# A change to a kernel

A Trainium2 kernel in raw Bass. Each change is traced through the code before it is run; then its result is given, and at the end why.

## The inputs

From the reference program:

~~~python
kernel_name = 'mk_macaron_d2_jaxref_r4_a55e92'
~~~

The reference program's inputs, by name, type and shape:

~~~text
L0_attn_x: float32 [8, 1024, 256]
L0_attn_W_qkv: float32 [256, 768]
L0_attn_W_o: float32 [256, 256]
L0_ffn_W_r: float32 [256, 256]
L0_ffn_W_k: float32 [256, 256]
L0_ffn_W_v: float32 [256, 256]
L0_ffn_mu_r: float32 [256]
L0_ffn_mu_k: float32 [256]
L1_attn_Wq: float32 [256, 256]
L1_attn_Wk: float32 [256, 256]
L1_attn_Wv: float32 [256, 256]
L1_attn_Wo: float32 [256, 256]
L1_ffn_W: float32 [256, 256]
L1_ffn_Wp: float32 [64, 256]
L1_ffn_bp: float32 [64]
L1_ffn_sim: float32 [64, 4]
L1_ffn_temp: float32 [1]
L1_ffn_Wd0: float32 [1, 256]
L1_ffn_Wu0: float32 [256, 1]
L1_ffn_Wd1: float32 [2, 256]
L1_ffn_Wu1: float32 [256, 2]
L1_ffn_Wd2: float32 [4, 256]
L1_ffn_Wu2: float32 [256, 4]
L1_ffn_Wd3: float32 [8, 256]
L1_ffn_Wu3: float32 [256, 8]
~~~

## The kernel

This version passes the check below. Parts that the changes do not touch are left out, as marked.

~~~python
import math
from contextlib import ExitStack
import numpy as np
import concourse.bass as bass
from concourse import mybir
F32 = mybir.dt.float32
F32R = mybir.dt.float32r
I32 = mybir.dt.int32
BF16 = mybir.dt.bfloat16
ALU = mybir.AluOpType
ACT = mybir.ActivationFunctionType
AX = mybir.AxisListType.X
P = 128
B, T, D = 8, 1024, 256
NB = B
H, DK = 16, 16
NT = T // P
KT = D // P
NP2 = NT // 2
CH = 512
NC = T // CH
G = 4
NG = H // G
HP = 32
PROJ = 64
RANKS = (1, 2, 4, 8)
NR = sum(RANKS)
NE = len(RANKS)
# ... lines 29 to 37 left out
def rope_table():
    inv = (1.0 / np.float32(10000.0) ** (np.arange(0, DK, 2, dtype=np.float32) / np.float32(DK))).astype(np.float32)
    freqs = np.outer(np.arange(T, dtype=np.float32), inv).astype(np.float32)
    emb = np.concatenate([freqs, freqs], -1)
    cos, sin = np.cos(emb), np.sin(emb)
    return np.stack([cos[:, 0::2].T, cos[:, 1::2].T, -sin[:, 0::2].T, sin[:, 1::2].T], axis=1).astype(np.float32)
def macaron(nc, a, out):
    ctx = ExitStack()
    with ctx:
        def sb(name, shape, dt=F32):
            return ctx.enter_context(nc.sbuf_tensor(name, shape, dt))
        def sem(name):
            return ctx.enter_context(nc.semaphore(name))
# ... lines 51 to 57 stand in the diff
        mu = sb("mu", [P, 2, 2, KT])
        bpb = sb("bpb", [P, PROJ])
        bsb = sb("bsb", [P, NE])
        first = sb("first", [P, NE])
        ident = sb("ident", [P, P])
        identb = sb("identb", [P, P], BF16)
# ... lines 64 to 70 stand in the diff
        vpad = sb("vpad", [P, NT, H, HP])
        stq = [sb(f"stq{i}", [P, G, T], F32R)[:] for i in range(2)]
        stk = [sb(f"stk{i}", [P, G, T], F32R)[:] for i in range(2)]
        stats = sb("stats", [P, NT, 6])
        mv = sb("mv", [P, NT, 2])
        varep = sb("varep", [P, NT])
        rstd = sb("rstd", [P, NT])
        ntmp = sb("ntmp", [P, 2 * H])
        small = sb("small", [P, 16, NT * NE])
        mhalf = sb("mhalf", [P, NE])
        mxa = sb("mxa", [P, 2, G * NT])
        mxb = sb("mxb", [P, 2, G * NT // 2])
# ... lines 83 to 85 left out
        with nc.sbuf_tensor("arena", [P, 74 * KB], F32) as arena:
            pass
        sb("under_third", [P, 32 * KB])
        third = [sb(n, [P, G, T], F32R)[:] for n in ("stq2", "stk2")]
        sb("over_third", [P, 10 * KB])
        def ar(at, *shape):
            n = math.prod(shape)
            v = arena[:, at * KB:at * KB + n]
            names = "abcd"[:len(shape)]
            return v.rearrange(f"p ({' '.join(names)}) -> p {' '.join(names)}", **dict(zip(names[1:], shape[1:]))) if len(shape) > 1 else v
        xm = [ar(0, KT, T), ar(8, KT, T)]
        kact = ar(16, KT, T)
        th = ar(24, NT, D)
        prod = ar(32, 2, 2, D)
        xns = [ar(at, NT, D) for at in (64, 64, 40, 64, 64, 32)]
# ... lines 101 to 111 stand in the diff
        pexp = ar(8, NPX, 2, CH)
        rhi = ar(32, 2, 2, CH)
        rlo = ar(40, 2, 2, CH)
        ra = ar(48, 2, 2, CH)
        rb = ar(56, 2, 2, CH)
        ytok = ar(64, NT, D)
        stq.append(third[0])
        stk.append(third[1])
        yT1 = ar(8, KT, T)
        ypv = ar(0, 2, CH)
        yrec = ar(4, NC, G, G)
        projb = ar(0, NT, PROJ)
# ... lines 124 to 130 left out
        rsim = ar(22, 16, NE)
        rbp = ar(23, P)
        kmean = ar(24, KT, H)
        ones = ar(25, P)
        bank = [ctx.enter_context(nc.psum_tensor(f"bank{i}", [P, 2 * CH], F32)) for i in range(4)]
        def ps(i, n=1):
            return bank[i // 2][:, (i % 2) * CH:(i % 2) * CH + n * CH]
        mm = nc.tensor.matmul
        w_in, w_mem, w_pool, w_norm = sem("w_in"), sem("w_mem"), sem("w_pool"), sem("w_norm")
        w_tr, w_cp, w_dve, w_act, w_ps2 = sem("w_tr"), sem("w_cp"), sem("w_dve"), sem("w_act"), sem("w_ps2")
        rope_d = nc.inline_tensor(rope_table(), name="rope_table").ap()
# ... lines 142 to 148 stand in the diff
                n = 0
                def load(dst, src):
# ... lines 151 to 163 stand in the diff
                    load(rawd[r0:r0 + r], a[f"L1_ffn_Wd{e}"])
                    for j in range(4):
                        load(rawu[:, :, j, r0:r0 + r], a[f"L1_ffn_Wu{e}"].rearrange("(k p) r -> p k r", p=P))
                    r0 += r
                for m, w in enumerate((a["L0_ffn_mu_k"], a["L0_ffn_mu_r"])):
                    load(mu[:, m, 0, :], w.rearrange("(k p) -> p k", p=P))
                load(bpb[:], a["L1_ffn_bp"].partition_broadcast(P))
                load(rsim[0:PROJ, 0], a["L1_ffn_sim"])
                load(rsim[0:PROJ, 1, 0:1], a["L1_ffn_temp"].partition_broadcast(PROJ))
                load(rsim[0:PROJ, 2, 0:1], a["L1_ffn_bp"].rearrange("(p o) -> p o", o=1))
# ... lines 174 to 193 stand in the diff
                select(ident[:], ALU.not_equal, 1.0, 0, [[-1, P]], 1).then_inc(w_pool, 1)
# ... lines 195 to 206 stand in the diff
                nc.gpsimd.tensor_tensor(rsim[0:PROJ, 5], rsim[0:PROJ, 5], mhalf[0:PROJ, 0:NE], ALU.pow).then_inc(w_norm, 1)
# ... lines 208 to 214 stand in the diff
                            src = raw[:, m, o, k * P:(k + 1) * P]
                            last = nc.tensor.transpose(ps(m)[:, k * D + o * P:k * D + (o + 1) * P], src, ident[:])
                    last.then_inc(w_tr, 1)
                for k in range(KT):
                    nc.tensor.transpose(ps(7)[:, k * PROJ:(k + 1) * PROJ], rawp[0:PROJ, k * P:(k + 1) * P],
                                        ident[0:PROJ, 0:PROJ])
                    nc.tensor.transpose(ps(7)[:, 128 + 16 * k:144 + 16 * k], rawd[0:16, k * P:(k + 1) * P],
                                        ident[0:16, 0:16])
                    last = nc.tensor.transpose(ps(7)[:, 160 + k * P:160 + (k + 1) * P],
                                               rawu[:, k].rearrange("p j r -> p (j r)"), ident[:])
# ... lines 225 to 233 left out
                mm(ps(2)[0:PROJ, 0:NE], ones[0:PROJ, 0:PROJ], rsim[0:PROJ, 3], start=True, stop=True).then_inc(w_ps2, 1)
# ... lines 235 to 237 left out
                mm(ps(4)[:, 0:NE], rbp[0:PROJ, :], rsim[0:PROJ, 6], start=True, stop=True).then_inc(w_ps2, 1)
# ... lines 239 to 243 left out
            def _(dve):
                dve.wait_ge(w_in, 16 * NLOAD)
                nc.vector.tensor_scalar(mu[:, :, 1, :], mu[:, :, 0, :], -1.0, 1.0, ALU.mult, ALU.add).then_inc(w_dve, 1)
                nc.vector.tensor_scalar(rsim[0:PROJ, 4, 1:2], rsim[0:PROJ, 1, 0:1], math.log(1.0 / 0.01), None,
                                        ALU.min).then_inc(w_dve, 1)
                nc.vector.tensor_tensor(rsim[0:PROJ, 3], rsim[0:PROJ, 0], rsim[0:PROJ, 0], ALU.mult).then_inc(w_dve, 1)
# ... lines 250 to 261 left out
                nc.vector.tensor_copy(wup[:], ps(7)[:, 160:160 + D])
                dve.wait_ge(w_tr, 9)
                nc.vector.tensor_copy(wo1[:].rearrange("p k c -> p (k c)"), ps(0))
                dve.wait_ge(w_ps2, 1)
                nc.vector.tensor_copy(rsim[0:PROJ, 5], ps(2)[0:PROJ, 0:NE]).then_inc(w_dve, 1)
                dve.wait_ge(w_act, 1)
                dve.wait_ge(w_norm, 2)
                nc.vector.scalar_tensor_tensor(out=rsim[0:PROJ, 7], in0=rsim[0:PROJ, 0], scalar=rsim[0:PROJ, 4, 0:1],
# ... lines 270 to 276 stand in the diff
                nc.vector.tensor_copy(bsb[:], ps(4)[:, 0:NE])
                wk = wqkv[:, :, D:2 * D].rearrange("p k (h d) -> p k h d", h=H)
                for k in range(KT):
                    nc.vector.reduce_sum(kmean[:, k], wk[:, k], AX).then_inc(w_dve, 1)
                dve.wait_ge(w_dve, 9)
                for k in range(KT):
                    nc.vector.scalar_tensor_tensor(out=wk[:, k], in0=kmean[:, k].unsqueeze(2).broadcast_to([P, H, DK]),
                                                   scalar=-1.0 / DK, in1=wk[:, k], op0=ALU.mult, op1=ALU.add)
                for s in (*stq[:2], *stk[:2]):
                    nc.vector.memset(s[MROW:P].bitcast(F32), 0.0).then_inc(w_dve, 1)
                dve.wait_ge(w_dve, 13)
                for s in stk[:2]:
                    nc.vector.memset(s[MROW:MROW + 2].bitcast(F32), 1.0)
# ... lines 290 to 296 stand in the diff
        max_in = [s[f"mrow{i}"] for i in range(NST)]
        halves_out = [s["halves0"], s["halves1"]]
        x_in = [s["x_in0"], s["x_in1"]]
        with nc.Fori(0, NB) as it:
            with nc.Block() as block:
                nsteps = [0]
                def rsqrt(y, v, tmp):
# ... lines 304 to 313 left out
                def ln_dve(n, c):
                    if n:
                        nc.vector.wait_ge(s["x_upd"], NP2 * (n - 1) + 2 * c + 2)
# ... lines 317 to 325 left out
                    nc.vector.tensor_scalar(varep[:, ts], mv[:, ts, 1], EPS, None, ALU.add).then_inc(s["ln_vareps"], 1)
                    nc.vector.wait_ge(s["ln_vareps"], NC * n + c + 1)
                    rsqrt(rstd[:, ts], varep[:, ts], ntmp[:, 0:4])
                    for t in range(4 * c, 4 * c + 4):
                        nc.vector.tensor_scalar(xns[n][:, t], x[:, t], mv[:, t, 0:1], rstd[:, t:t + 1], ALU.subtract,
                                                ALU.mult).then_inc(s["xn_done"], 1)
# ... lines 332 to 339 left out
                def ln_act(n, c):
                    for k in range(KT):
                        nc.scalar.wait_ge(s["xT_ps"], 4 * n + 2 * c + k + 1)
                        nc.scalar.copy(xnT[:, k, PAD + CH * c:PAD + CH * (c + 1)], ps(2 * c + k)).then_inc(s["xT"], 1)
# ... lines 344 to 347 left out
                def ffn_pool(f, n):
                    for c in range(NC):
                        xT_ready(nc.gpsimd, n, c)
                        for k in range(KT):
                            nc.gpsimd.tensor_scalar(xm[1][:, k, c * CH:(c + 1) * CH],
                                                    xnT[:, k, PAD - 1 + c * CH:PAD - 1 + (c + 1) * CH], mu[:, 1, 1, k:k + 1],
                                                    zcol[:], ALU.mult, ALU.add).then_inc(s["mix_r"], 1)
                def ffn_dve(f, n):
                    for c in range(NC):
                        for m in range(2):
                            for k in range(KT):
                                nc.vector.wait_ge(s[("mix_k", "mix_r")[m]], 4 * f + 2 * c + k + 1)
                                nc.vector.scalar_tensor_tensor(out=xm[m][:, k, c * CH:(c + 1) * CH],
                                                               in0=xnT[:, k, PAD + c * CH:PAD + (c + 1) * CH],
                                                               scalar=mu[:, m, 0, k:k + 1], in1=xm[m][:, k, c * CH:(c + 1) * CH],
                                                               op0=ALU.mult, op1=ALU.add).then_inc(s["mix"], 1)
                    for p in range(NP2):
                        nc.vector.wait_ge(s["th_done"], NP2 * f + p + 1)
                        nc.vector.wait_ge(s["o_ps"], NP2 * f + p + 1)
                        nc.vector.scalar_tensor_tensor(out=prod[:, p % 2].rearrange("p t c -> p (t c)"),
                                                       in0=th[:, 2 * p:2 * p + 2].rearrange("p t c -> p (t c)"), scalar=1.0, in1=ps(4 + p),
                                                       op0=ALU.add, op1=ALU.mult).then_inc(s["prod_done"], 1)
                        nc.vector.wait_ge(s["prod_done"], NP2 * f + p + 1)
                        xv = x[:, 2 * p:2 * p + 2]
                        nc.vector.scalar_tensor_tensor(out=xv, in0=prod[:, p % 2], scalar=0.25, in1=xv, op0=ALU.mult,
                                                       op1=ALU.add).then_inc(s["x_upd"], 1)
# ... lines 374 to 398 left out
                def ffn_act(f, n):
                    for c in range(NC):
# ... lines 401 to 405 left out
                        for m in range(KT):
                            nc.scalar.wait_ge(s["kT_ps"], 4 * f + 2 * c + m + 1)
                            nc.scalar.activation(kact[:, m, c * CH:(c + 1) * CH], ps(4 + 2 * c + m), ACT.Relu).then_inc(s["relu_done"], 1)
# ... lines 409 to 412 left out
                        for p in (2 * c, 2 * c + 1):
                            nc.scalar.wait_ge(s["r_ps"], NP2 * f + p + 1)
                            nc.scalar.activation(th[:, 2 * p:2 * p + 2].rearrange("p t c -> p (t c)"), ps(p), ACT.Tanh,
                                                 scale=0.5).then_inc(s["th_done"], 1)
                def lin_pe():
                    for c in range(NC):
                        ln_pe(1, c)
                        xT_ready(nc.tensor, 1, c)
                        for m in range(KT):
                            for k in range(KT):
                                last = mm(ps(4 + 2 * c + m), wqkv[:, k, m * P:(m + 1) * P],
                                          xnT[:, k, PAD + c * CH:PAD + (c + 1) * CH], start=k == 0, stop=k == KT - 1)
# ... lines 425 to 482 stand in the diff
                            ready(2 * p + i)
                            for g in range(kn):
                                last = mm(ps(b0 + p)[:, i * D:(i + 1) * D], yt[:, g, (2 * p + i) * P:(2 * p + i + 1) * P], w[:, g],
                                          start=g == 0, stop=g == kn - 1)
                        last.then_inc(s["oproj_ps"], 1)
                def attn_out_dve(n, ln, b0):
                    for p in range(NP2):
                        nc.vector.wait_ge(s["oproj_ps"], NP2 * n + p + 1)
                        xv = x[:, 2 * p:2 * p + 2]
                        nc.vector.tensor_tensor(xv, xv, ps(b0 + p).rearrange("p (t c) -> p t c", t=2), ALU.add).then_inc(s["x_upd"], 1)
                        if p % 2:
                            ln_dve(ln, p // 2)
                def lin_act():
                    for c in range(NC):
                        ln_act(1, c)
                        for m in range(KT):
                            nc.scalar.wait_ge(s["q_ps"], 2 * c + m + 1)
                            nc.scalar.copy(qT[:, m, c * CH:(c + 1) * CH], ps(4 + 2 * c + m)).then_inc(s["qT_done"], 1)
                    for p in range(NP2):
                        nc.scalar.wait_ge(s["kv_ps"], p + 1)
                        if p >= 2:
# ... lines 504 to 527 stand in the diff
                        nc.vector.reduce_sum(kvar[:, p % 2].rearrange("p t h -> p (t h)"),
                                             ksq[:, p % 2].rearrange("p t (h d) -> p (t h) d", h=H), AX).then_inc(s["kvar_done"], 1)
                        nc.vector.wait_ge(s["kvar_done"], p + 1)
                        v = kvar[:, p % 2].rearrange("p t h -> p (t h)")
# ... lines 532 to 558 stand in the diff
                        if t % 4 == 0:
                            ln_pe(n, t // 4)
                        xT_ready(nc.tensor, n, t // 4)
                        for k in range(KT):
                            last = mm(ps(4 + t // 4)[:, (t % 4) * RS:(t % 4) * RS + RW], xnT[:, k, tok(t)], wroute[:, k],
                                      start=k == 0, stop=k == KT - 1)
                        if t % 4 == 3:
                            last.then_inc(s["rt_ps"], 1)
                    for t in range(NT):
                        for k in range(KT):
                            mm(ps(t // 2)[:, (t % 2) * D:(t % 2 + 1) * D], xnT[:, k, tok(t)], wf1[:, k], start=k == 0 and t % 2 == 0,
# ... lines 570 to 575 left out
                    for t in range(NT):
                        last = mm(ps(t // 2)[:, (t % 2) * D:(t % 2 + 1) * D], dgT[0:NR, t], wup[0:NR], start=False, stop=True,
                                  skip_group_check=True)
                        if t % 2:
                            last.then_inc(s["base_ps"], 1)
                def exp_act(g, n):
# ... lines 582 to 588 left out
                    nc.scalar.copy(dgT[0:NR].rearrange("p q c -> p (q c)"), ps(6, 2)[0:NR, :]).then_inc(s["dgT_done"], 1)
                RSTEPS = 18
                def exp_dve(g, n):
# ... lines 592 to 636 left out
                    for p in range(NP2):
                        nc.vector.wait_ge(s["base_ps"], NP2 * g + p + 1)
                        xv = x[:, 2 * p:2 * p + 2]
                        nc.vector.scalar_tensor_tensor(out=xv, in0=ps(p).rearrange("p (t c) -> p t c", t=2), scalar=0.5, in1=xv,
                                                       op0=ALU.mult, op1=ALU.add).then_inc(s["x_upd"], 1)
# ... lines 642 to 649 left out
                PER = 3
# ... lines 651 to 653 left out
                EARLY = 9
                def spread(g, i):
                    at = PER * i + (EARLY if g == 0 else 0)
# ... lines 657 to 680 left out
                def ring_free(*unit):
                    if ring[unit] >= RB:
                        nc.tensor.wait_ge(s["ring_used"], ring[unit] - RB + 1)
                def ring_filled(*unit):
                    nc.vector.wait_ge(s["ring_full"], ring[unit] + 1)
                def sm_sync():
                    sp = nc.sync
                    sp.wait_ge(s["x_upd"], 4 * NP2)
                    sp.dma_start(ropet[:].rearrange("p a t -> p (a t)"),
                                 rope_d.rearrange("i a t -> i (a t)").unsqueeze(1).broadcast_to([DK // 2, H, 4 * T])).then_inc(s["rope_in"], 16)
                    for u in range(2 * NC):
# ... lines 692 to 694 left out
                        sp.wait_ge(s["rope_hi"], u + 1)
                        sp.dma_start(dst[0].rearrange("o r t -> r o t")[:, :, cs], rhi[:, u % 2]).then_inc(halves_out[u % 2], 16)
                        sp.wait_ge(s["rope_lo"], u + 1)
                        sp.dma_start(dst[1].rearrange("o r t -> r o t")[:, :, cs], rlo[:, u % 2]).then_inc(halves_out[u % 2], 16)
                    for i in range(2):
                        sp.wait_ge(halves_out[i], 16 * 2 * NC)
                    for g in range(NG):
                        b = g % NST
                        if g == NST - 1:
                            sp.wait_ge(s["third_rows"], 3)
                        if g >= NST:
                            max_rows(g - NST)
                            max_rows(g - NST + 1)
                            sp.wait_ge(s["t_ps"], NTU * (g - NST + 1))
                            sp.wait_ge(max_in[b], 32 * (g // NST))
                        sp.dma_start(stq[b][MROW:MROW + 2].bitcast(F32).rearrange("p h t -> p (h t)"), zero_d).then_inc(stack_in[b], 16)
                        def rows(dram, half, n):
                            v = dram.rearrange("s o (i h) t -> (s o i) (h t)", h=H)
                            return v[DK * half:DK * (half + n), G * T * g:G * T * (g + 1)]
                        for st, r, src in ((stq[b], 0, rows(q_d, 0, 2)), (stq[b], 2, rows(q_d, 0, 2)), (stk[b], 0, rows(k_d, 0, 2)),
                                           (stk[b], 2, rows(k_d, 1, 1)), (stk[b], 3, rows(k_d, 0, 1))):
                            n = src.shape[0]
                            sp.dma_start(st[DK * r:DK * r + n].bitcast(F32).rearrange("p h t -> p (h t)"), src).then_inc(stack_in[b], 16)
                    for g in range(NG - NST + 1, NG):
                        max_rows(g)
                def max_rows(g):
                    nc.sync.wait_ge(s["ring_used"], ring["m", g, 0] + 1)
# ... lines 722 to 724 left out
                def sm_pe():
                    for c in range(NC):
                        ln_pe(4, c)
                        xT_ready(nc.tensor, 4, c)
                        for qk, w in enumerate((wq1, wk1)):
                            u = 2 * c + qk
                            if u >= 2:
                                nc.tensor.wait_ge(s["rope_ab"], 3 * (u - 1))
# ... lines 733 to 736 left out
                            last.then_inc(s["qk_ps"], 1)
                    for p in range(NP2):
# ... lines 739 to 741 left out
                        last.then_inc(s["v1_ps"], 1)
                    def score(g, i):
# ... lines 744 to 753 left out
                        last.then_inc(s["ring_full"], 1)
                    def max_transpose(g):
                        nc.tensor.wait_ge(s["mx_comb"], g + 1)
                        ring_free("m", g, 0)
                        nc.tensor.transpose(ring_bank("m", g, 0)[0:G * NT, 0:P], mxa[:, g % 2], ident[:]).then_inc(s["ring_full"], 1)
# ... lines 759 to 770 left out
                    def values(g, i):
# ... lines 772 to 780 left out
                        for j in range(G):
                            last = mm(ps(4)[HP * j:HP * (j + 1), CH - n:CH], vpad[:, kb, G * g + j], pexp[:, (u - 1 + j // 2) % NPX, j % 2, 0:n],
                                      start=kb == 0, stop=kb == 4 * c + 3, tile_position=(0, HP * j))
                        last.then_inc(s["pv_done"], 1)
                    def y_transpose(g, c):
                        yu = NC * g + c
                        nc.tensor.wait_ge(s["ypv_done"], yu + 1)
                        ring_free("y", g, c)
                        for b in range(4):
                            last = nc.tensor.transpose(ring_bank("y", g, c)[:, b * P:(b + 1) * P], ypv[:, yu % 2, b * P:(b + 1) * P], ident[:])
                        last.then_inc(s["ring_full"], 1)
                    for i in range(NSU):
# ... lines 793 to 798 stand in the diff
                    for u in range(NTU * NG + 2):
                        g, i = divmod(u, NTU)
                        if u + 1 < NTU * NG:
                            tscore(*divmod(u + 1, NTU))
                        if g + 1 < NG:
                            for k in spread(g, i)[:2]:
                                score(g + 1, k)
                        if u % 2 and u >= 3:
                            values(*divmod(u - 2, NTU))
                        if g + 1 < NG:
# ... lines 809 to 817 left out
                    nc.tensor.wait_ge(s["exp_done"], NTU * NG)
                    for c in range(NC):
                        nc.tensor.wait_ge(s["ring_used"], ring["y", NG - 1, c] + 1)
# ... lines 821 to 827 left out
                def sm_dve():
                    nc.vector.wait_ge(s["rope_in"], 16)
                    def low_half(u):
                        nc.vector.wait_ge(s["rope_hi"], u + 1)
                        if u >= 2:
                            nc.vector.wait_ge(halves_out[u % 2], 32 * (u // 2))
                        nc.vector.tensor_tensor(rlo[:, u % 2].bitcast(F32R), ra[:, u % 2], rhi[:, u % 2], ALU.subtract).then_inc(s["rope_lo"], 1)
                    for u in range(2 * NC):
                        c = u // 2
                        cs = slice(c * CH, (c + 1) * CH)
                        nc.vector.wait_ge(s["qk_ps"], u + 1)
                        if u >= 2:
                            low_half(u - 2)
                            nc.vector.wait_ge(s["rope_lo"], u - 1)
                        src = ps(4 + 2 * (u % 2), 2).rearrange("p (o c) -> p o c", o=2)
                        nc.vector.tensor_tensor(ra[:, u % 2], src, ropet[:, 0:2, cs], ALU.mult).then_inc(s["rope_ab"], 1)
                        for o in range(2):
                            nc.vector.tensor_tensor(rb[:, u % 2, o], src[:, 1 - o], ropet[:, 2 + o, cs], ALU.mult).then_inc(s["rope_ab"], 1)
                    for u in (2 * NC - 2, 2 * NC - 1):
                        low_half(u)
                    def maxima(g, i):
# ... lines 849 to 851 left out
                        nc.vector.reduce_max(dst, ring_bank("s", g, i)[:, 0:k1 - k0], AX).then_inc(s["ring_used"], 1)
                    def combine(g):
                        nc.vector.wait_ge(s["ring_used"], ring["s", g, NSU - 1] + 1)
                        late = mxa[:, g % 2].rearrange("p (h q) -> p h q", h=G)[:, :, NT // 2:NT]
                        nc.vector.tensor_tensor(late, late, mxb[:, g % 2].rearrange("p (h q) -> p h q", h=G), ALU.max).then_inc(s["mx_comb"], 1)
                    def negate(g):
# ... lines 858 to 861 left out
                        nc.vector.tensor_scalar(mhi[:, g % 2], mt, -1.0, None, ALU.mult).then_inc(s["m_hl"], 1)
                        nc.vector.wait_ge(s["m_hl"], g + 1)
                        nc.vector.scalar_tensor_tensor(out=mlo[:, g % 2], in0=mt, scalar=-1.0,
                                                       in1=mhi[:, g % 2].bitcast(F32), op0=ALU.mult,
                                                       op1=ALU.subtract).then_inc(s["ring_used"], 1)
                    def finish(g, c):
# ... lines 868 to 870 left out
                        nc.vector.reciprocal(yrec[:, yu % 2], yt[:, :, :, DK]).then_inc(s["y_rec"], 1)
                        nc.vector.wait_ge(s["y_rec"], yu + 1)
                        nc.vector.tensor_tensor(ytok[:, 4 * c:4 * c + 4, G * DK * g:G * DK * (g + 1)].rearrange("p b (j d) -> p b j d", j=G),
                                                yt[:, :, :, 0:DK], yrec[:, yu % 2].unsqueeze(3).broadcast_to([P, 4, G, DK]),
                                                ALU.mult).then_inc(s["ring_used"], 1)
# ... lines 876 to 896 left out
                def sums_out(g, c):
                    nc.scalar.wait_ge(s["pv_done"], (NTU * g + (8 if c == 0 else NTU)) // 2)
                    if NC * g + c >= 2:
                        nc.scalar.wait_ge(s["ring_full"], ring["y", g - 1, c] + 1)
                    nc.scalar.copy(ypv[:, c], ps(4)).then_inc(s["ypv_done"], 1)
                def sm_act():
                    for c in range(NC):
                        ln_act(4, c)
                    for u in range(2 * NC):
                        nc.scalar.wait_ge(s["rope_r"], u + 1)
                        if u >= 2:
                            nc.scalar.wait_ge(halves_out[u % 2], 32 * (u // 2))
                        nc.scalar.copy(rhi[:, u % 2].bitcast(F32R), ra[:, u % 2]).then_inc(s["rope_hi"], 1)
                    for p in range(NP2):
                        nc.scalar.wait_ge(s["v1_ps"], p + 1)
                        nc.scalar.copy(vpad[:, 2 * p:2 * p + 2, :, 0:DK],
                                       ps(p).rearrange("p (t h d) -> p t h d", t=2, h=H)).then_inc(s["v1_done"], 1)
                    for g in range(NG):
                        for i, (c, kb, hp) in enumerate(tunits):
# ... lines 916 to 920 left out
                            nc.scalar.activation(pexp[:, u % NPX, :, 0:n], ps(2 * (u % 2), 2).rearrange("p (j c) -> p j c", j=2)[:, :, 0:n],
                                                 ACT.Exp, scale=DK ** -0.5).then_inc(s["exp_done"], 1)
# ... lines 923 to 926 left out
                    for c in range(NC):
                        for k in range(KT):
                            nc.scalar.wait_ge(s["yT1_ps"], 2 * c + k + 1)
                            nc.scalar.copy(yT1[:, k, c * CH:(c + 1) * CH], ps(2 + k)).then_inc(s["yT1_done"], 1)
                def sm_pool():
                    for u in range(2 * NC):
                        c, qk = u // 2, u % 2
                        nc.gpsimd.wait_ge(s["rope_ab"], 3 * (u + 1))
                        nc.gpsimd.tensor_tensor(ra[:, u % 2], ra[:, u % 2], rb[:, u % 2], ALU.add).then_inc(s["rope_r"], 1)
                    nc.gpsimd.wait_ge(s["rope_lo"], 2 * NC)
                    for h in halves_out:
                        nc.gpsimd.wait_ge(h, 16 * 2 * NC)
                    for st in (stq[2], stk[2]):
                        nc.gpsimd.memset(st[MROW:P].bitcast(F32), 0.0).then_inc(s["third_rows"], 1)
                    nc.gpsimd.wait_ge(s["third_rows"], 2)
                    nc.gpsimd.memset(stk[2][MROW:MROW + 2].bitcast(F32), 1.0).then_inc(s["third_rows"], 1)
                    for g in range(NG):
                        for i in DIAG:
# ... lines 945 to 947 left out
                            nc.gpsimd.affine_select(out=v, in_=v, compare_op=ALU.is_ge, fill=0.0, base=0, pattern=[[0, 2], [1, P]],
                                                    channel_multiplier=-1).then_inc(s["causal_done"], 1)
# ... lines 950 to 952 left out
                def _(sp):
                    for c in range(NC):
                        sp.dma_start(x[:, 4 * c:4 * c + 4], chunk(a["L0_attn_x"], c)).then_inc(x_in[c], 16)
                    sm_sync()
                    for c in range(NC):
                        sp.wait_ge(s["x_upd"], 5 * NP2 + 2 * c + 2)
                        sp.dma_start(chunk(out, c), x[:, 4 * c:4 * c + 4]).then_inc(s["x_out"], 16)
                    sp.wait_ge(s["x_out"], 16 * NC)
# ... lines 961 to 1011 left out
~~~

## The check

Each version is built for the chip and then run in the instruction-level simulator with its race detector on. The run must end, and the outputs must be finite and agree with the reference within bounds. A version can fail by a data race, a semaphore race, a deadlock, NaN or inf, wrong values, a read of memory that it has not written, or a refusal by the build. The simulator fills memory that was never written with NaN and refuses most reads of bytes that still belong to an earlier tile.

## Change 1, to the kernel above

~~~diff
--- before.py
+++ after.py
@@ -51,7 +51,7 @@
         wr0, wk0, wv0, wq1, wk1, wv1, wf1 = (
             sb(n, [P, KT, D]) for n in ("wr0", "wk0", "wv0", "wq1", "wk1", "wv1", "wf1"))
         wqkv = sb("wqkv", [P, KT, 3 * D])
-        wo0 = sb("wo0", [P, NG, D])
+        wo0 = sb("wo0", [P, KT, D])
         wo1 = sb("wo1", [P, KT, D])
         wroute = sb("wroute", [P, KT, RW])
         wup = sb("wup", [P, D])
@@ -64,7 +64,8 @@
         maskneg = sb("maskneg", [P, P], BF16)
         mask01 = sb("mask01", [P, P])
         hmask = sb("hmask", [P, H // KT])
-        smask = sb("smask", [P, H // KT, HP])
+        pmask = sb("pmask", [P, 2])
+        bdmask = sb("bdmask", [P, H // KT, DK])
         zcol = sb("zcol", [P, 1])
         x = sb("x", [P, NT, D])
         xnT = sb("xnT", [P, KT, PAD + T])
@@ -101,11 +102,11 @@
         qT = ar(0, KT, T)
         khT = ar(8, KT, T)
         kh = ar(16, NT, D)
-        qbd = ar(24, 2, H, P)
-        scm = ar(40, G, CH)
+        qbd = ar(24, KT, 2, T)
+        scm = [ar(40, G, CH), ar(64, G, CH)]
         ksq = ar(48, 2, 2, D)
-        ssb = ar(52, 2, NG, P)
-        yT = ar(56, NG, T)
+        ssb = ar(52, 2, KT, P)
+        yT = ar(54, KT, T)
         kvar = ar(72, 2, 2, H)
         krs = ar(73, 2, 2, H)
         ropet = ar(0, 4, T)
@@ -142,7 +143,7 @@
         q_d = nc.dram_tensor("q_halves", (2, 2, P, T), F32).ap()
         k_d = nc.dram_tensor("k_halves", (2, 2, P, T), F32).ap()
         zero_d = nc.inline_tensor(np.zeros((2, G * T), np.float32), name="zero_rows").ap()
-        NLOAD = 8 + 1 + G + 1 + NE * 5 + 2 + 1 + 3
+        NLOAD = 8 + 1 + 1 + 1 + NE * 5 + 2 + 1 + 3
         with nc.allow_non_contiguous_dma(reason="small weights, once"), nc.Block() as block:
             @block.sync
             def _(sp):
@@ -151,13 +152,12 @@
                     nonlocal n
                     sp.dma_start(dst, src).then_inc(w_in, 16)
                     n += 1
-                sp.wait_ge(w_mem, 3)
+                sp.wait_ge(w_mem, 2)
                 for i, w in enumerate((a["L0_ffn_W_r"], a["L0_ffn_W_k"], a["L0_ffn_W_v"], a["L1_attn_Wq"], a["L1_attn_Wk"],
                                        a["L1_attn_Wv"], a["L1_ffn_W"], a["L1_attn_Wo"])):
                     load(raw[:, i], w.rearrange("(k p) c -> p k c", p=P))
                 load(wqkv[:], a["L0_attn_W_qkv"].rearrange("(k p) c -> p k c", p=P))
-                for j in range(G):
-                    load(wo0[HP * j:HP * j + DK], a["L0_attn_W_o"].rearrange("(g j d) o -> j d g o", g=NG, j=G)[j])
+                load(wo0[:], a["L0_attn_W_o"].rearrange("(k p) c -> p k c", p=P))
                 load(rawp[0:PROJ], a["L1_ffn_Wp"])
                 r0 = 0
                 for e, r in enumerate(RANKS):
@@ -174,20 +174,17 @@
                 assert n == NLOAD, n
             @block.gpsimd
             def _(pool):
-                nc.gpsimd.memset(wo0[:], 0.0).then_inc(w_mem, 1)
                 nc.gpsimd.memset(rawu[:], 0.0).then_inc(w_mem, 1)
                 nc.gpsimd.memset(rawd[:], 0.0).then_inc(w_mem, 1)
-                for t, v in ((ident, 0.0), (identb, 0.0), (maskneg, 0.0), (mask01, 1.0), (hmask, 1.0), (smask, 0.0),
-                             (ones, 1.0)):
+                for t, v in ((ident, 0.0), (identb, 0.0), (maskneg, 0.0), (mask01, 1.0), (hmask, 1.0), (ones, 1.0)):
                     nc.gpsimd.memset(t[:], v).then_inc(w_pool, 1)
                 nc.gpsimd.memset(xnT[:, :, 0:PAD], 0.0)
                 nc.gpsimd.memset(zcol[:], 0.0)
-                nc.gpsimd.memset(vpad[:], 1.0)
+                nc.gpsimd.memset(vpad[:], 0.0)
                 nc.gpsimd.memset(mhalf[:], -0.5)
                 for e in range(NE):
                     nc.gpsimd.memset(first[:, e:e + 1], float(NE - e))
-                pool.wait_ge(w_pool, 7)
-                nc.gpsimd.memset(smask[:, :, 0:DK], 1.0).then_inc(w_pool, 1)
+                pool.wait_ge(w_pool, 6)
                 def select(t, op, fill, base, pattern, cm):
                     return nc.gpsimd.affine_select(out=t, in_=t, compare_op=op, fill=fill, base=base,
                                                    pattern=pattern, channel_multiplier=cm)
@@ -195,12 +192,9 @@
                 select(identb[:], ALU.not_equal, 1.0, 0, [[-1, P]], 1).then_inc(w_pool, 1)
                 select(maskneg[:], ALU.is_ge, MASKED, 0, [[-1, P]], 1).then_inc(w_pool, 1)
                 select(mask01[:], ALU.is_ge, 0.0, 0, [[1, P]], -1).then_inc(w_pool, 1)
-                pool.wait_ge(w_pool, 8)
-                for t, pat in ((hmask[:], [[-DK, H // KT]]), (smask[:], [[-DK, H // KT], [0, HP]])):
-                    neg = [[-s, c] for s, c in pat]
-                    select(t, ALU.is_ge, 0.0, 0, pat, 1).then_inc(w_pool, 1)
-                    pool.wait_ge(w_pool, 13 if t is not None and len(pat) == 1 else 15)
-                    select(t, ALU.is_ge, 0.0, DK - 1, neg, -1).then_inc(w_pool, 1)
+                select(hmask[:], ALU.is_ge, 0.0, 0, [[-DK, H // KT]], 1).then_inc(w_pool, 1)
+                pool.wait_ge(w_pool, 11)
+                select(hmask[:], ALU.is_ge, 0.0, DK - 1, [[DK, H // KT]], -1).then_inc(w_pool, 1)
                 pool.wait_ge(w_dve, 4)
                 nc.gpsimd.tensor_scalar(rsim[0:PROJ, 5], rsim[0:PROJ, 5], 1e-24, None, ALU.max).then_inc(w_norm, 1)
                 pool.wait_ge(w_norm, 1)
@@ -208,7 +202,7 @@
             @block.tensor
             def _(pe):
                 pe.wait_ge(w_in, 16 * NLOAD)
-                pe.wait_ge(w_pool, 9)
+                pe.wait_ge(w_pool, 7)
                 for m in range(7):
                     for k in range(KT):
                         for o in range(KT):
@@ -270,7 +264,9 @@
                                                in1=rsim[0:PROJ, 5], op0=ALU.mult, op1=ALU.mult).then_inc(w_dve, 1)
                 dve.wait_ge(w_dve, 5)
                 nc.vector.tensor_copy(rsim[0:PROJ, 6], rsim[0:PROJ, 7]).then_inc(w_dve, 1)
-                dve.wait_ge(w_pool, 7)
+                dve.wait_ge(w_pool, 12)
+                nc.vector.reduce_sum(pmask[:], hmask[:].rearrange("p (i a) -> p a i", a=2), AX)
+                nc.vector.tensor_copy(bdmask[:], hmask[:].unsqueeze(2).broadcast_to([P, H // KT, DK]))
                 nc.vector.tensor_scalar(rbp[0:PROJ, :], ones[0:PROJ, :], rsim[0:PROJ, 2, 0:1], None, ALU.mult).then_inc(w_dve, 1)
                 dve.wait_ge(w_ps2, 2)
                 nc.vector.tensor_copy(wroute[:, :, PROJ + NR:RW], ps(3)[:, 0:16].rearrange("p (k c) -> p k c", k=KT)[:, :, 0:NE])
@@ -290,7 +286,7 @@
         names = ("x_in0 x_in1 x_out ln_stats ln_aggr ln_vareps newton xn_done xT_ps xT mix_k mix_r mix kT_ps relu_done kact_done r_ps th_done o_ps "
                  "prod_done x_upd q_ps qT_done qbd_done kv_ps ksq_done v_done kvar_done kvar_eps kh_done khT_ps khT_done "
                  "sc_ps sc_masked y_ps yT_done st_ps state_done oproj_ps rt_ps rt_step rt_act dgT_ps dgT_done base_ps "
-                 "rope_in qk_ps rope_ab rope_r rope_hi rope_lo halves0 halves1 stack0 stack1 stack2 third_rows v1_ps v1_done ring_full ring_used mx_comb "
+                 "lin_zero sm_one k_done v_scaled sc_copied sc_sel rope_in qk_ps rope_ab rope_r rope_hi rope_lo halves0 halves1 stack0 stack1 stack2 third_rows v1_ps v1_done ring_full ring_used mx_comb "
                  "m_hl mrow0 mrow1 mrow2 t_ps exp_done causal_done pv_done ypv_done y_rec yT1_ps yT1_done").split()
         s = {n: sem(n) for n in names}
         stack_in = [s[f"stack{i}"] for i in range(NST)]
@@ -425,58 +421,69 @@
                             last.then_inc(s["q_ps"], 1)
                     for p in range(NP2):
                         if p >= 2:
-                            nc.tensor.wait_ge(s["kh_done"], p - 1)
-                            nc.tensor.wait_ge(s["v_done"], p - 1)
+                            nc.tensor.wait_ge(s["k_done"], p - 1)
+                            nc.tensor.wait_ge(s["v_scaled"], p - 1)
                         for i in range(2):
                             for k in range(KT):
                                 last = mm(ps(2 * (p % 2) + i), xnT[:, k, tok(2 * p + i)], wqkv[:, k, D:3 * D], start=k == 0,
                                           stop=k == KT - 1)
                         last.then_inc(s["kv_ps"], 1)
                     for t in range(NT):
-                        nc.tensor.wait_ge(s["kh_done"], t // 2 + 1)
+                        nc.tensor.wait_ge(s["k_done"], t // 2 + 1)
                         nc.tensor.wait_ge(s["qT_done"], 2 * (t // 4) + 2)
                         for k in range(KT):
                             last = nc.tensor.transpose(ps(4 + 2 * (t // 4) + k)[:, (t % 4) * P:(t % 4 + 1) * P],
                                                        kh[:, t, k * P:(k + 1) * P], ident[:])
                             if t % 4 == 3:
                                 last.then_inc(s["khT_ps"], 1)
-                    nc.tensor.wait_ge(s["v_done"], NP2)
+                    nc.tensor.wait_ge(s["lin_zero"], 1)
+                    nc.tensor.wait_ge(s["v_scaled"], NP2)
                     def scores(t):
                         nc.tensor.wait_ge(s["khT_done"], 2 * (t // 4) + 2)
-                        for g in range(NG):
-                            u = NG * t + g
-                            nc.tensor.wait_ge(s["qbd_done"], KT * t + g // 2 + 1)
-                            if u >= 2:
-                                nc.tensor.wait_ge(s["sc_masked"], u - 1)
-                            mm(ps(u % 2), khT[:, g // 2, t * P:(t + 1) * P],
-                               qbd[:, t % 2, G * g:G * g + G], start=True, stop=True).then_inc(s["sc_ps"], 1)
+                        nc.tensor.wait_ge(s["qbd_done"], 4 * (t // 4) + 4)
+                        for k in range(KT):
+                            for r in range(G):
+                                if t and k == 0:
+                                    nc.tensor.wait_ge(s[("sc_masked", "sc_copied")[r // 2]], 2 * (t - 1) + r % 2 + 1)
+                                rows = slice(HP * r, HP * (r + 1))
+                                last = mm(ps(r)[:, k * D:(k + 1) * D], khT[rows, k, t * P:(t + 1) * P],
+                                          qbd[rows, k, :, t * P:(t + 1) * P], start=k == 0, stop=k == KT - 1,
+                                          skip_group_check=True)
+                                if k == KT - 1:
+                                    last.then_inc(s["sc_ps"], 1)
                     scores(0)
                     for t in range(NT):
                         if t < NT - 1:
                             if t:
                                 nc.tensor.wait_ge(s["state_done"], t)
-                            for g in range(NG):
-                                last = mm(ps(4)[:, g * P:(g + 1) * P], kh[:, t, (g // 2) * P:(g // 2 + 1) * P],
-                                          vpad[:, t, G * g:G * g + G], start=t == 0 and g == 0, stop=t == NT - 2,
+                            else:
+                                nc.tensor.wait_ge(s["khT_done"], 4)
+                            for k in range(KT):
+                                last = mm(ps(4)[:, k * P:(k + 1) * P], kh[:, t, k * P:(k + 1) * P],
+                                          vpad[:, t, 8 * k:8 * k + 8, 0:DK], start=t == 0 and k == 0, stop=t == NT - 2,
                                           skip_group_check=True)
                             last.then_inc(s["st_ps"], 1)
-                        y = ps(2 + t % 2)
+                            scores(t + 1)
+                        y = ps(5 + t % 2)
                         if t >= 2:
                             nc.tensor.wait_ge(s["yT_done"], t - 1)
-                        for g in range(NG):
-                            if t:
-                                nc.tensor.wait_ge(s["state_done"], t)
-                                mm(y[:, g * P:(g + 1) * P], ssb[:, (t - 1) % 2, g], qT[:, g // 2, t * P:(t + 1) * P], start=True,
+                        if t:
+                            nc.tensor.wait_ge(s["state_done"], t)
+                            for k in range(KT):
+                                mm(y[:, k * P:(k + 1) * P], ssb[:, (t - 1) % 2, k], qT[:, k, t * P:(t + 1) * P], start=k == 0,
                                    stop=False, skip_group_check=True)
-                            nc.tensor.wait_ge(s["sc_masked"], NG * t + g + 1)
-                            for j in range(G):
-                                last = mm(y[HP * j:HP * (j + 1), g * P:(g + 1) * P], vpad[:, t, G * g + j],
-                                          scm[:, g, j * P:(j + 1) * P], start=t == 0, stop=True, skip_group_check=True,
-                                          tile_position=(0, HP * j))
+                        nc.tensor.wait_ge(s["sc_masked"], 2 * t + 2)
+                        nc.tensor.wait_ge(s["sc_sel"], 2 * t + 2)
+                        vrow = vpad[:, t].rearrange("p h c -> p (h c)")
+                        for k in range(KT):
+                            for o in range(2):
+                                for r in range(G):
+                                    at = HP * (8 * k + 2 * r + o) - DK * o
+                                    last = mm(y[HP * r:HP * (r + 1), k * P:(k + 1) * P], vrow[:, at:at + HP],
+                                              scm[t % 2][:, r, (2 * k + o) * P:(2 * k + o + 1) * P], start=t == 0 and k == 0 and o == 0,
+                                              stop=o == 1, skip_group_check=True, tile_position=(0, HP * r))
                         last.then_inc(s["y_ps"], 1)
-                        if t < NT - 1:
-                            scores(t + 1)
-                    attn_out_pe(0, yT, wo0, NG, 4, lambda t: nc.tensor.wait_ge(s["yT_done"], t + 1))
+                    attn_out_pe(0, yT, wo0, KT, 4, lambda t: nc.tensor.wait_ge(s["yT_done"], (t + 1 if t < 2 else NT)))
                 def attn_out_pe(n, yt, w, kn, b0, ready):
                     for p in range(NP2):
                         for i in range(2):
@@ -504,24 +511,39 @@
                             nc.scalar.wait_ge(s["kvar_done"], p - 1)
                         kv = ps(2 * (p % 2), 2).rearrange("p (t c) -> p t c", t=2)
                         nc.scalar.activation(ksq[:, p % 2], kv[:, :, 0:D], ACT.Square).then_inc(s["ksq_done"], 1)
-                        nc.scalar.copy(vpad[:, 2 * p:2 * p + 2, :, 0:DK],
-                                       kv[:, :, D:2 * D].rearrange("p t (h d) -> p t h d", h=H)).then_inc(s["v_done"], 1)
+                        nc.scalar.copy(kh[:, 2 * p:2 * p + 2], kv[:, :, 0:D]).then_inc(s["k_done"], 1)
                     for c in range(NC):
                         for k in range(KT):
                             nc.scalar.wait_ge(s["khT_ps"], 2 * c + k + 1)
                             nc.scalar.copy(khT[:, k, c * CH:(c + 1) * CH], ps(4 + 2 * c + k)).then_inc(s["khT_done"], 1)
+                    def raw_scores(t):
+                        for i in range(2):
+                            nc.scalar.wait_ge(s["sc_ps"], G * t + 3 + i)
+                            if t >= 2:
+                                nc.scalar.wait_ge(s["y_ps"], t - 1)
+                            nc.scalar.copy(scm[t % 2][:, 2 + i], ps(2 + i)).then_inc(s["sc_copied"], 1)
+                    raw_scores(0)
                     for t in range(NT):
+                        if t + 1 < NT:
+                            raw_scores(t + 1)
                         nc.scalar.wait_ge(s["y_ps"], t + 1)
-                        nc.scalar.copy(yT[:, :, t * P:(t + 1) * P], ps(2 + t % 2).rearrange("p (g c) -> p g c", g=NG)).then_inc(s["yT_done"], 1)
+                        nc.scalar.copy(yT[:, :, t * P:(t + 1) * P], ps(5 + t % 2)[:, 0:D].rearrange("p (k c) -> p k c", k=KT)).then_inc(s["yT_done"], 1)
                 def lin_pool():
-                    nc.gpsimd.wait_ge(s["x_upd"], NP2)
+                    nc.gpsimd.memset(vpad[:, :, :, DK:DK + 1], 0.0).then_inc(s["lin_zero"], 1)
+                    for c in range(NC):
+                        for k in range(KT):
+                            nc.gpsimd.wait_ge(s["qT_done"], 2 * c + k + 1)
+                            for o in range(2):
+                                nc.gpsimd.tensor_scalar(qbd[:, k, o, c * CH:(c + 1) * CH], qT[:, k, c * CH:(c + 1) * CH],
+                                                        pmask[:, o:o + 1], zcol[:], ALU.mult, ALU.add).then_inc(s["qbd_done"], 1)
                     for t in range(NT):
-                        nc.gpsimd.wait_ge(s["qT_done"], 2 * (t // 4) + 2)
-                        if t >= 2:
-                            nc.gpsimd.wait_ge(s["sc_ps"], NG * (t - 1))
-                        for k in range(KT):
-                            nc.gpsimd.tensor_tensor(qbd[:, t % 2, 8 * k:8 * k + 8], qT[:, k, t * P:(t + 1) * P].unsqueeze(1).broadcast_to([P, 8, P]),
-                                                    hmask[:].unsqueeze(2).broadcast_to([P, 8, P]), ALU.mult).then_inc(s["qbd_done"], 1)
+                        for i in range(2):
+                            nc.gpsimd.wait_ge(s["sc_copied"], 2 * t + i + 1)
+                            v = scm[t % 2][:, 2 + i].rearrange("p (j c) -> p j c", j=G)
+                            nc.gpsimd.affine_select(out=v, in_=v, compare_op=ALU.is_ge, fill=0.0, base=0, pattern=[[0, G], [1, P]],
+                                                    channel_multiplier=-1).then_inc(s["sc_sel"], 1)
+                    nc.gpsimd.wait_ge(s["y_ps"], NT)
+                    nc.gpsimd.memset(vpad[:, :, :, DK:DK + 1], 1.0).then_inc(s["sm_one"], 1)
                 def lin_dve():
                     for p in range(NP2):
                         nc.vector.wait_ge(s["ksq_done"], p + 1)
@@ -532,27 +554,26 @@
                         nc.vector.tensor_scalar(v, v, DK * EPS, None, ALU.add).then_inc(s["kvar_eps"], 1)
                         nc.vector.wait_ge(s["kvar_eps"], p + 1)
                         rsqrt(krs[:, p % 2].rearrange("p t h -> p (t h)"), v, ntmp[:])
-                        nc.vector.wait_ge(s["v_done"], p + 1)
+                        nc.vector.wait_ge(s["k_done"], p + 1)
                         for i in range(2):
                             last = nc.vector.scalar_tensor_tensor(
-                                out=kh[:, 2 * p + i].rearrange("p (h d) -> p h d", h=H),
-                                in0=ps(2 * (p % 2) + i)[:, 0:D].rearrange("p (h d) -> p h d", h=H), scalar=math.sqrt(DK),
+                                out=vpad[:, 2 * p + i, :, 0:DK],
+                                in0=ps(2 * (p % 2) + i)[:, D:2 * D].rearrange("p (h d) -> p h d", h=H), scalar=math.sqrt(DK),
                                 in1=krs[:, p % 2, i].unsqueeze(2).broadcast_to([P, H, DK]), op0=ALU.mult, op1=ALU.mult)
-                        last.then_inc(s["kh_done"], 1)
+                        last.then_inc(s["v_scaled"], 1)
                     for t in range(NT):
-                        for g in range(NG):
-                            nc.vector.wait_ge(s["sc_ps"], NG * t + g + 1)
-                            if t:
-                                nc.vector.wait_ge(s["y_ps"], t)
-                            nc.vector.tensor_tensor(scm[:, g].rearrange("p (j c) -> p j c", j=G),
-                                                    ps((NG * t + g) % 2).rearrange("p (j c) -> p j c", j=G),
-                                                    mask01[:].unsqueeze(1).broadcast_to([P, G, P]), ALU.mult).then_inc(s["sc_masked"], 1)
                         if t < NT - 1:
                             nc.vector.wait_ge(s["st_ps"], t + 1)
-                            nc.vector.tensor_tensor(ssb[:, t % 2].rearrange("p (a b) c -> p a (b c)", a=2),
-                                                    ps(4).rearrange("p (a c) -> p a c", a=2),
-                                                    smask[:].rearrange("p h c -> p (h c)").unsqueeze(1).broadcast_to([P, 2, 2 * P]),
+                            nc.vector.tensor_tensor(ssb[:, t % 2], ps(4)[:, 0:D].rearrange("p (k c) -> p k c", k=KT),
+                                                    bdmask[:].rearrange("p h d -> p (h d)").unsqueeze(1).broadcast_to([P, KT, P]),
                                                     ALU.mult).then_inc(s["state_done"], 1)
+                        for r in range(2):
+                            nc.vector.wait_ge(s["sc_ps"], G * t + r + 1)
+                            if t >= 2:
+                                nc.vector.wait_ge(s["y_ps"], t - 1)
+                            nc.vector.tensor_tensor(scm[t % 2][:, r].rearrange("p (j c) -> p j c", j=G),
+                                                    ps(r).rearrange("p (j c) -> p j c", j=G),
+                                                    mask01[:].unsqueeze(1).broadcast_to([P, G, P]), ALU.mult).then_inc(s["sc_masked"], 1)
                     attn_out_dve(0, 2, 4)
                 def exp_pe(g, n):
                     for t in range(NT):
@@ -793,6 +814,7 @@
                         score(0, i)
                     max_transpose(0)
                     nc.tensor.wait_ge(s["v1_done"], NP2)
+                    nc.tensor.wait_ge(s["sm_one"], 1)
                     for k in range(EARLY):
                         score(1, k)
                     tscore(0, 0)
~~~

### Trace

1. Hunks in order.
 - wo0 becomes [P,KT,D]. smask goes; pmask [P,2] and bdmask [P,8,16] come.
 - Arena: qbd is (KT,2,T) at 24, scm is two buffers at 40 and 64, ssb is at 52, yT at 54.
 - NLOAD loses three loads; the w_mem wait drops to 2.
 - Pool preamble: six counted memsets, vpad zeroed, w_pool renumbered. PE waits for 7, DVE for 12, and DVE builds pmask and bdmask.
 - Six new semaphores.
 - lin_pe: new k_done/v_scaled waits, row-tiled scores into banks 0-3, state in bank 4, y in banks 5 and 6.
 - lin_act: copies k, and copies scores of banks 2 and 3.
 - lin_pool: loses `nc.gpsimd.wait_ge(s["x_upd"], NP2)`, builds all of qbd, selects scm, toggles vpad column DK.
 - lin_dve: scales v, masks banks 0 and 1, masks the state.
 - sm_pe waits for sm_one.

2. Preamble counts. Loads change from 8+1+4+1 to 8+1+1+1, matching the four `wo0` loads made one. w_mem receives two increments, rawu and rawd. w_pool: six memsets, then ident 7, identb 8, maskneg 9, mask01 10, hmask 11, hmask second 12. `pool.wait_ge(w_pool, 11)` stands before the second hmask select, and PE's 7 covers ident and ones. DVE's 12 covers hmask. The new DVE instructions increment nothing, so w_dve 9 and 13 keep their meaning. Closed.

3. Masks. hmask[p,j] is 1 where p//16 = j. pmask[p,a] sums j = 2i+a, which gives the parity of the head in its pair. bdmask repeats hmask over 16 columns, giving 128 columns per k. Both are written in the first Block and read in the loop's Block, as wup and wroute are. Legal shapes; closed.

4. Arena bytes. qT 0-8 KiB, khT 8-16, kh 16-24, qbd 2·2·1024·4 = 16 KiB at 24-40, scm[0] 40-48, ksq 48-52, ssb 52-54, yT 54-62, scm[1] 64-72, kvar 72. None overlap within the stage. scm[1] lies on xns[1]; its first writes, at t=1, follow sc_ps from PE, which comes after the ln(1) transposes. xns[2] at 40 is written after oproj_ps, so after all y matmuls. Those two close. qbd on the earlier stage's `th = ar(24, NT, D)` and `prod = ar(32, 2, 2, D)` stays open for step 9.

5. Row-tiled scores. For r=3, khT[96:128] and qbd[96:128] have K=32, M=128, N=256. Row tile r writes only bank r; the Trainium skill says row tiles must not share a bank at once, and here they do not. k=0 starts bank r and clears its bits, k=1 writes columns 256-511 with clear bits and overwrites. The row start of 96 is among the positions named (0/32/64/96). Score columns (2k+o)·128 match the later `scm[t % 2][:, r, (2 * k + o) * P:...]`.

6. y and state. For o=0, at = 32·head, and columns 16-31 must be zero; for o=1, at starts 16 earlier and takes the previous head's zeros first. Column DK is zeroed by lin_pool before lin_zero, columns 17-31 by the preamble. Output rows 32r+16o+d in block k match wo0's `(k p)` order. At t=0 each quadrant r gets one start at k=0,o=0; k=1 overwrites clear columns. At t=1 the k=0 state matmul starts and k=1 overwrites. State bank 4 starts once, at t=0,k=0, and accumulates to t=6. Moving the per-token, per-head factor from k to v preserves each product. Values close.

7. Scheduling, t=0: PE st waits khT_done 4, then scores(1) waits sc_masked 1,2 and sc_copied 1,2. DVE makes state 0 then masks 0; ACT has already run raw_scores(0). Middle, t=3: st waits state_done 3, scores(4) waits sc_masked 7,8 and sc_copied 7,8, y_3 waits yT_done 2 and sc_sel 8. ACT raw_scores(4) waits sc_ps 19,20 and y_ps 3, all issued earlier. Last, t=7: no st, y waits state_done 7, sc_masked 16, sc_sel 16. No cycle. ssb[t%2] is rewritten after st_ps t+1, whose matmul follows y_{t-1}; matmuls complete in program order, by the Trainium skill's TensorE page.

8. Tail. attn_out p=0 uses bank 4 after state_done 7; p=1 waits yT_done 8 before bank 5. sm_one follows y_ps 8, and PE waits for it before any values matmul. Closed.

9. Who keeps Pool off th and prod? Pool's first write is `qbd[:, k, o, c * CH:(c + 1) * CH]` after `qT_done` 1. With c=0: k=0,o=0 covers KiB 24-26; k=0,o=1 covers 28-30; k=1,o=0 covers 32-34. th tiles 4 and 5, read by ffn_dve at p=2, are exactly KiB 28-30; prod[0], written and read at p=2, is 32-34. The removed line required all four x_upd increments, hence every th and prod read, before qbd.

10. Does qT_done imply that anyway? qT_done 1 comes from ACT after q_ps 1, from PE after ln_pe(1,0) and xT of chunk 0, from DVE's ln_dve(1,0). That waits x_upd 2·0+2 = 2 only, so p=0 and p=1. ACT has written every th by then if lin_act follows ffn_act, but DVE's reads at p=2,3 are the issue. If DVE runs ln_dve(1,0) between p=1 and p=2, the chain leaves p=2 unordered against Pool. If DVE runs it after p=3, the xn_done increments come after the th and prod accesses and the chain orders them.

11. The lines that place that call (374 onward) are left out. The printed signs favour interleaving: attn_out_dve has `if p % 2: ln_dve(ln, p // 2)`, ln_dve waits per chunk, ffn_dve takes an n that its printed part never uses, and the removed wait asked for all of x_upd, which only matters if chunk 0 may run ahead. The other new waits in lin_pool, qT_done and later sc_copied, supply nothing about p=2 or p=3.

12. Weighing. Load counts, masks, PSUM groups, waits and tail close. The remaining fault is the dropped x_upd wait: Pool's qbd chunk 0 against DVE's th[4:6] read and prod[0] accesses. Timing may hide it, but the race detector needs an order, and the printed chain gives one only up to p=1 under interleaving. A data race is the forecast, with the unseen call position as the remaining doubt.

Verdict before the run: it fails with a data race (chance of passing: 31 in 100).

### Result

The version failed with a data race.

~~~text
RaceCondition: Single-core race (core 0)
WRITE(arena) without proper synchronization with prior op READ(arena) which is DVE instruction #119, but this WRITE is only synchronized with DVE instructions through #118.
Prior Instruction I-1241 : DVE TensorScalarPtr wait:S[o_ps]>=3 out=[dt.float32@arena_set+8192:[[18944, 128], [1, 512]]] in=[dt.float32@arena_set+7168:[[18944, 128], [1, 512]], 1, dt.float32@bank3_set:[[1024, 128], [1, 512]]] op0=AluOpType.add reverse0=False op1=AluOpType.mult reverse1=False apply_transpose=False is_tensor_scalar_addr=False is_scalar_tensor_tensor=True is_tensor_tensor_scan=False negate_second_output=False  update:S[prod_done]++1
Current Instruction I-359 :  PL TensorScalarPtr out=[dt.float32@arena_set+7168:[[18944, 128], [1, 512]]] in=[dt.float32@arena_set:[[18944, 128], [1, 512]], dt.float32@pmask_set+1:[[2, 128], [1, 1]], dt.float32@zcol_set:[[1, 128], [1, 1]]] op0=AluOpType.mult reverse0=False op1=AluOpType.add reverse1=False apply_transpose=False is_tensor_scalar_addr=False is_scalar_tensor_tensor=False is_tensor_tensor_scan=False negate_second_output=False  update:S[qbd_done]++1
~~~

## Trying a fix

Step 9 found it: Pool I-359 writes `qbd[:, 0, 1, 0:CH]` at arena column 7168, while DVE I-1241 reads th from column 8192's pair input 7168 at p=2, DVE instruction #119. `qT_done` orders Pool only through #118, so the deleted `x_upd` wait must return.

~~~diff
--- before.py
+++ after.py
@@ -531,4 +531,5 @@
                 def lin_pool():
                     nc.gpsimd.memset(vpad[:, :, :, DK:DK + 1], 0.0).then_inc(s["lin_zero"], 1)
+                    nc.gpsimd.wait_ge(s["x_upd"], NP2)
                     for c in range(NC):
                         for k in range(KT):
~~~

The fourth `x_upd` increment follows every th read and prod access of the first `ffn_dve`, so all qbd writes come after them. DVE reaches that increment without needing qbd, so no cycle arises, and later `x_upd` increments follow PE's waits on Pool. The bytes of `vpad` lie outside the arena, so its memset may stay in front. A second fault in the row-tiled scores or the rebuilt masks could still show, but the counts and banks recount cleanly. Chance of passing: 86 in 100.

The patched version passed the check.

The run confirms that the restored wait cures the race; the patched version was not run on a chip. In the cause, "from column 8192's pair input 7168" mixes two operands: 7168 is the th input, 8192 the output in `prod[0]`. The patch asks for more than the bytes need. Of chunk 0's pieces, k=0, o=1 needs only `prod_done` 3, k=1, o=0 needs `x_upd` 3, and k=0, o=0 needs no further wait.

## Why change 1 failed

The rule, from the code and the message: bytes that another engine writes again need a wait, or a barrier, that covers their last use, for each chunk written. Before the change `nc.gpsimd.wait_ge(s["x_upd"], NP2)` stood before every qbd write and gave that cover. The Trainium skill's architecture page calls unsynchronised concurrent access to one memory a real hazard, so a chip could get wrong data; not run.

The trace in hindsight. The forecast was right. Steps 9 and 10 decided it. Two phrases are false. Step 10, "DVE's reads at p=2,3 are the issue": only p=2 is exposed, since th[6:8] (30-32) and prod[1] (34-36) are overwritten only by c=1 writes, after `qT_done` 3. Step 11, "supply nothing about p=2 or p=3": `qT_done` 3 descends from `ln_dve(1, 1)`, which waits for `x_upd` 4, so it covers both, though too late for c=0. Step 11's leaning towards `ln_dve(1, 0)` between p=1 and p=2 rested on printed signs, the call itself being in left-out lines; "through #118" bears it out. The overlap of prod[0] with the k=1, o=0 piece at 32-34 has the same missing wait; the message reports only the th read.

To carry over. When a rewrite drops a wait in front of writes to bytes that an earlier stage used, list the old reads and writes of those bytes. Then check, for each piece written, that its remaining waits order it after the last old use of the bytes which that piece overwrites. Here `qbd` kept its place and its 16 KiB; the order of its writes and the waits before them changed.
